# A change to a kernel

A Trainium2 kernel in raw Bass. Each change is traced through the code before it is run; then its result is given, and at the end why.

## The inputs

The reference program's inputs, by name, type and shape:

~~~text
x: float32 [3125, 256]
src: int32 [100000]
dst: int32 [100000]
edge_attr_3: float32 [100000, 3]
edge_attr_4: float32 [100000, 4]
edge_attr_8: float32 [100000, 8]
edge_weight: float32 [100000]
L0_gnn_W6: float32 [256, 256]
L0_gnn_b6: float32 [256]
L0_gnn_W7: float32 [256, 256]
L0_gnn_b7: float32 [256]
L0_gnn_Wp: float32 [256, 256]
L0_gnn_bp: float32 [256]
L1_gnn_w1_s: float32 [64, 64]
L1_gnn_w1_v: float32 [64, 64]
L1_gnn_wsc_s: float32 [64, 64]
L1_gnn_wsc_v: float32 [64, 64]
L1_gnn_w2_s: float32 [128, 64]
L1_gnn_w2_v: float32 [128, 64]
L1_gnn_fc_w1: float32 [8, 64]
L1_gnn_fc_w2: float32 [64, 64]
L1_gnn_fc_w3: float32 [64, 256]
L1_gnn_g_s: float32 [64]
L1_gnn_g_v: float32 [64]
L2_gnn_W: float32 [256, 256]
L2_gnn_a_src: float32 [8, 32]
L2_gnn_a_dst: float32 [8, 32]
L2_gnn_edge_W: float32 [256, 3]
L2_gnn_edge_b: float32 [256]
L2_gnn_bias: float32 [256]
L3_gnn_W: float32 [256, 256]
L3_gnn_b: float32 [256]
~~~

## The kernel

This version passes the check below. Parts that the changes do not touch are left out, as marked.

~~~python
from contextlib import ExitStack
import numpy as np
import concourse.bass as bass
from concourse import mybir
F32, I32, BF16 = mybir.dt.float32, mybir.dt.int32, mybir.dt.bfloat16
ALU, ACT, AX = mybir.AluOpType, mybir.ActivationFunctionType, mybir.AxisListType
def up(n, m):
    return -(-n // m) * m
P = 128
N, E, D = 3125, 100000, 256
NB = -(-N // P)
NPAD = NB * P
LAST = N - (NB - 1) * P
BJ = 16
EJ = up(-(-E // P), BJ)
EF = E - (P - 1) * EJ
PADS = EJ - EF
H, HD = 8, 32
MUL = 64
NCD = up((E + (P - 1) * NB) // P, 8)
GS = 2
NUS = up((E + (GS * P - 1) * NB) // (GS * P), 16)
NCS = NUS * GS
RD, RS = 8, 16
# ... lines 25 to 27 left out
TW = D + H
# ... lines 29 to 34 left out
    def n(self, k):
        return self.base + k
# ... lines 37 to 41 left out
    def s(self, c, ring):
        return self.sems[c % ring]
    def n(self, c, ring):
        return self.base[c % ring] + 16 * (c // ring + 1)
# ... lines 46 to 56 left out
def program(nc, t, out):
    with ExitStack() as ctx:
        v, a, pe, g, sp = nc.vector, nc.scalar, nc.tensor, nc.gpsimd, nc.sync
# ... lines 60 to 70 left out
        def dram(name, shape, dt=F32):
# ... lines 72 to 74 left out
        ps = [ctx.enter_context(nc.psum_tensor(f"bank{i}", [P, 512], F32))[:, :] for i in range(8)]
        rec_d_dram, rec_s_dram = dram("rec_d", (P * NCD + PADS, RD)), dram("rec_s", (P * NCS + PADS, RS))
# ... lines 77 to 82 left out
        din_dram = dram("din_dram", (NB, P))
# ... lines 84 to 87 left out
        ident, iota = sb("ident", P), sb("iota", P)
        lane = sb("lane", 1)
        rec_d = sb("rec_d_sb", NCD * RD)
        big = sb("big", NCS * RS)
        acc = sb("acc", 2 * NCD * H)
# ... lines 93 to 95 left out
        deg_d, deg_s = sb("deg_d", 2 * NB), sb("deg_s", 2 * NB)
# ... lines 97 to 104 left out
        def cut(buf, at, n, *dims):
            r = buf[:, at:at + n]
            if len(dims) == 2:
                r = r.rearrange("p (a b) -> p a b", a=dims[0])
            if len(dims) == 3:
                r = r.rearrange("p (a b c) -> p a b c", a=dims[0], b=dims[1])
            return r
# ... lines 112 to 119 left out
        def by_rank(table):
            rows_in = table.shape[0] - PADS
            return table[0:rows_in].rearrange("(p c) r -> p (c r)", p=P)
        v_step, a_step = signal("vector_step"), signal("scalar_step")
        def then_v(ins):
            ins.then_inc(v_step.s, 1)
            v_step.over(1)
            v.wait_ge(v_step.s, v_step.n(0))
        def drained(ins):
            v.drain()
# ... lines 130 to 134 left out
        def meet():
            for eng in (v, a, pe, g):
                eng.drain().then_inc(met.s, 1)
# ... lines 138 to 159 left out
        scattered_s, scattered_d, deg_kept = signal("scattered_s"), signal("scattered_d"), signal("degrees_kept")
# ... lines 161 to 203 left out
        earlier = ring[:, o:o + 4 * BJ]
# ... lines 205 to 225 left out
        ones, before = small[:, 0:P], small[:, P:2 * P]
# ... lines 227 to 239 left out
        DIN = 9600
        def prepare_pool():
# ... lines 242 to 248 left out
            g.memset(pad_s.rearrange("p (c r) -> p c r", r=RS)[:, :, S_SL], -1.0).then_inc(made.s, 1)
# ... lines 250 to 276 left out
        def load_lanes(buf, name, j0, nj, landed):
            for p0, part in lane_rows(name, j0, nj):
                sp.dma_start(buf[p0:p0 + part.shape[0], 0:part.shape[1]], part).then_inc(landed.s, 16)
        def prepare_sync():
# ... lines 281 to 287 left out
            sp.dma_start(rec_s_dram[0:P * NCS].rearrange("(p n c) r -> p n (c r)", p=P, n=RS),
                         rows(pad_s, RS, NCS)).then_inc(prefilled.s, 16)
# ... lines 290 to 298 left out
            sp.dma_start(key_dram[6 * P:EJ], turned_key[0:EJ - 6 * P, 6 * P:7 * P]).then_inc(key_out.s, 16)
            sp.wait_ge(key_out.s, 32)
            for b in range(NBATCH):
                if b >= 2:
                    sp.wait_ge(bcast_used.s, bcast_used.n(b - 1))
                sp.dma_start(bcast[b % 2].rearrange("p j e -> p (j e)"),
                             key_dram[b * BJ:(b + 1) * BJ].rearrange("(o j) p -> o (j p)", o=1)
                             .to_broadcast([P, BJ * P])).then_inc(bcast_in.s(b, 2), 16)
# ... lines 307 to 312 left out
        def prepare_scalar():
# ... lines 314 to 316 left out
            for part in range(QUARTERS):
                js = slice(part * EH, (part + 1) * EH)
                landed += 16 * 3 * (3 if part * EH < EF else 2)
                a.wait_ge(attrs_in.s, landed)
                a.copy(stage_s[:, js, S_SH:S_SH + 4], ea4_raw).then_inc(attrs_staged.s, 1)
                a.copy(stage_s[:, js, S_EA:S_EA + 8], ea8_raw).then_inc(attrs_staged.s, 1)
                a.copy(stage_d[:, js, D_EA:D_EA + 3], ea3_raw).then_inc(attrs_staged.s, 1)
                a.copy(stage_d[:, js, D_W], w_raw[:, js]).then_inc(attrs_staged.s, 1)
            for b in range(NBATCH):
                a.wait_ge(step_done.s, step_done.n(b + 1))
                a.copy(snap[b % 2].rearrange("p j k -> p (j k)"), ps[2 + b % 2][:, 0:(BJ + 1) * NB]
                       ).then_inc(prefix_kept.s, 1)
                for half in range(2):
                    ins = a.copy(lane_hot[b % 2][half].rearrange("p j e -> p (j e)"), hot_bank[half])
# ... lines 331 to 356 left out
        def rank_tensor(b):
# ... lines 358 to 363 left out
            pe.matmul(bank[:, 0:nk * NB].rearrange("p (j k) -> p j k", j=nk), ident, rows(carry, nk, NB),
# ... lines 365 to 371 left out
            for half in range(2):
                for q in range(HT):
                    ins = pe.transpose(hot_bank[half][:, q * P:(q + 1) * P], hot_lo[b % 2][:, half * HT + q, :],
# ... lines 375 to 384 left out
        def prepare_tensor():
# ... lines 386 to 388 left out
            for q in range(7):
                width = min(P, EJ - q * P)
                ins = pe.transpose(key_bank[q // 4][0:width, (q % 4) * P:(q % 4 + 1) * P],
                                   key_f[:, q * P:q * P + width], ident)
# ... lines 393 to 422 left out
        def block_starts_vector():
# ... lines 424 to 426 left out
            drained(v.tensor_scalar(base, firsts, float(GS * P), None, ALU.mult))
        def block_places_vector(b):
            js = slice(b * BJ, (b + 1) * BJ)
# ... lines 430 to 436 left out
            table_rows(0, js, b, NCS)
        def count_vector(k, b):
            js, hi = slice(b * BJ, (b + 1) * BJ), hot_hi[2 + k]
            v.tensor_tensor(cnt_lo[b % 2][k], rows(iota_p, BJ, P), lanes(key_lo[k][:, js], BJ, P), ALU.is_equal)
            drained(v.tensor_tensor(hi, rows(iota_p[:, 0:NB], BJ, NB), lanes(key_hi[k][:, js], BJ, NB), ALU.is_equal))
            v.tensor_tensor(cnt_w[b % 2][k], hi.rearrange("p j (o k) -> p j o k", o=1).to_broadcast([P, BJ, 4, NB]),
                            w_part[:, :, js].rearrange("p s (j o) -> p j s o", o=1).to_broadcast([P, BJ, 4, NB]),
# ... lines 444 to 448 left out
        def unit_starts(unit, counted_edges, ends):
            drained(v.tensor_scalar(units_i, counted_edges, float(unit - 1), None, ALU.add))
            drained(v.tensor_scalar(units_i, units_i, unit.bit_length() - 1, None, ALU.logical_shift_right))
            drained(v.tensor_copy(units, units_i))
            drained(v.tensor_tensor_scan(ends, units, zeros.to_broadcast([P, NB]), 0.0, ALU.add, ALU.add))
            drained(v.tensor_tensor(firsts, ends, units, ALU.subtract))
        def start_vector():
            drained(v.tensor_copy(nodes, deg_d_first[:, NB:2 * NB]))
            v.drain().then_inc(totals.s, 1)
            v.wait_ge(offsets_in.s, 1)
            unit_starts(P, ps[0][:, 5 * NB:6 * NB], ends_d)
            drained(v.tensor_scalar(start, firsts, float(P), None, ALU.mult))
            v.tensor_tensor(start, start, ps[0][:, 4 * NB:5 * NB], ALU.add).then_inc(start_ready.s, 1)
        def rank_vector(b):
            js = slice(b * BJ, (b + 1) * BJ)
# ... lines 464 to 475 left out
        def rows_vector(b):
            v.drain()
# ... lines 478 to 482 left out
            table_rows(1, slice(b * BJ, (b + 1) * BJ), b, NCD)
        def table_rows(k, js, b, chunks):
# ... lines 485 to 490 left out
            if padded < BJ:
                n = BJ - padded
                drained(v.tensor_scalar(place[:, 0:n], iota[:, 0:n], float(P * chunks + b * BJ + padded - EF), pad_lane,
                                       ALU.add, ALU.mult))
                drained(v.tensor_tensor(place_hi[:, padded:BJ], place_hi[:, padded:BJ], place[:, 0:n], ALU.add))
            v.scalar_tensor_tensor(out=row_of[k][:, js], in0=place_lo, scalar=float(chunks), in1=place_hi,
                                   op0=ALU.mult, op1=ALU.add).then_inc(rows_ready.s, 1)
        def bucket_numbers(nb, j, number, ends, out_i):
# ... lines 499 to 501 left out
            return v.tensor_scalar(out_i[:, 0:j], bucket_of[:, 0:j], float(nb - 1), None, ALU.min)
        def count_fields_vector():
# ... lines 504 to 517 left out
            v.drain().then_inc(fields_staged.s, 1)
        def prepare_vector():
            for buf in (src_i, dst_i):
                v.memset(buf[:, EF:EJ], 4095)
            v.memset(w_raw[:, EF:EJ], 0.0)
            v.drain().then_inc(consts.s, 1)
# ... lines 524 to 529 left out
            v.tensor_scalar(ident, iota, lane[:, 0:1], None, ALU.is_equal)
            v.tensor_scalar(before, iota, lane[:, 0:1], None, ALU.is_gt)
            v.tensor_scalar(at_or_behind, iota, lane[:, 0:1], -1.0, ALU.is_le, ALU.mult)
            v.tensor_scalar(pad_lane, lane, float(P - 1), None, ALU.is_equal)
# ... lines 534 to 536 left out
            v.drain().then_inc(consts.s, 1)
# ... lines 538 to 543 left out
            v.drain().then_inc(consts.s, 1)
# ... lines 545 to 548 left out
            v.drain().then_inc(fields_staged.s, 1)
            block_starts_vector()
            v.wait_ge(key_turned.s, 1)
            for q in range(7):
                width = min(P, EJ - q * P)
# ... lines 554 to 567 left out
                        count_vector(k, b - 2)
            v.wait_ge(counted_used.s, 2)
            degrees_vector(0, deg_s)
            degrees_vector(1, deg_d_first)
            start_vector()
            for b in range(NBATCH + 3):
                if b < NBATCH:
                    rank_vector(b)
                if b >= 3:
                    rows_vector(b - 3)
            v.wait_ge(number_made.s, 2)
            bucket_numbers(NB, JS, number_s, ends_s, bucket_i).then_inc(numbers_ready.s, 1)
            v.drain()
            bucket_numbers(NB, JD, number_d, ends_d, block_i).then_inc(numbers_ready.s, 1)
# ... lines 582 to 588 stand in the diff
        o += 2 * P
        h1 = cut(acc, o, 2 * 512, 2, 512)
# ... lines 591 to 605 stand in the diff
        rec_turned, rec_kept = signal("rec_turned"), signal("rec_kept")
        first_done, first_act = signal("first_done"), signal("first_act")
        second_done, second_act = signal("second_done"), signal("second_act")
        third_done, w_kept = signal("third_done"), signal("w_kept")
# ... lines 610 to 626 stand in the diff
                             t["L1_gnn_fc_w1"]).then_inc(fc_in.s, 16)
            for k in range(2):
                sp.dma_start(fc2[k * MUL:(k + 1) * MUL, k * MUL:(k + 1) * MUL],
                             t["L1_gnn_fc_w2"]).then_inc(fc_in.s, 16)
# ... lines 631 to 636 stand in the diff
                        sp.wait_ge(rec_turned.s, n - 2)
                        sp.wait_ge(w_kept.s, 8 * (n - 2))
                    sp.dma_start(rec_b[:, n % 3, :], by_rank(rec_s_dram)[:, n * P:(n + 1) * P]
                                 ).then_inc(rec_b_in.s(n, 3), 16)
                i = n - 2
                if i >= 0:
# ... lines 643 to 711 stand in the diff
                    i = c // 8
# ... lines 713 to 719 stand in the diff
                    a.wait_ge(third_done.s, c + 1)
                    if k == 0:
# ... lines 722 to 741 stand in the diff
        table_out, col_turned, col_kept = signal("table_out"), signal("col_turned"), signal("col_kept")
        col_product, col_ended = signal("col_product"), signal("col_ended")
        var_ready, root_ready = signal("var_ready"), signal("root_ready")
        table_ready, weights_in = signal("table_ready"), signal("weights_in")
        stats = ring[:, 5000:5000 + NB * 6].rearrange("p (b s) -> p b s", s=6)
        mv = ring[:, 5200:5200 + NB * 2].rearrange("p (b s) -> p b s", s=2)
        rstd = ring[:, 5300:5300 + NB]
        def root_scalar(buf):
            a.wait_ge(var_ready.s, var_ready.n(1))
            a.activation(buf, buf, ACT.Sqrt).then_inc(root_ready.s, 1)
            var_ready.over(1)
        def reciprocal_of_root(buf):
            v.wait_ge(root_ready.s, root_ready.n(1))
# ... lines 755 to 769 left out
        def write_table(table, view):
            sp.wait_ge(table_ready.s, table_ready.n(1))
            sp.dma_start(table.rearrange("(b p) k -> p b k", p=P), view).then_inc(table_out.s, 16)
            table_ready.over(1)
            table_out.over(16)
# ... lines 775 to 778 left out
        def linear_tensor(view, weight, width=D):
            for n in range(NB + 2):
                if n < NB:
                    if n >= 4:
                        pe.wait_ge(col_kept.s, col_kept.n(n - 3))
                    for k in range(2):
                        ins = pe.transpose(ps[n % 4][:, k * P:(k + 1) * P], view[:, n, k * P:(k + 1) * P], ident)
# ... lines 786 to 795 left out
        def linear_keep(b):
# ... lines 797 to 799 left out
            a.copy(turned[:, b % 4, :], ps[b % 4][:, 0:D]).then_inc(col_kept.s, 1)
# ... lines 801 to 813 left out
        x_zeroed, x_in, rec_in = signal("x_zeroed"), signal("x_in"), signal("rec_in")
        hot_made, din_picked, normed = signal("hot_made"), signal("din_picked"), signal("normed")
        norm_squared, norm_rooted = signal("norm_squared"), signal("norm_rooted")
        weighed, summed, added = signal("weighed"), signal("summed"), signal("added")
# ... lines 818 to 821 left out
        staged = cut(big, 0, NB * TW, NB, TW)
        acc0 = cut(acc, 0, NB * D, NB, D)
        xg = cut(big, NB * TW, RG * TW, RG, TW)
        onehot = cut(acc, NB * D, 16 * P, 16, P)
# ... lines 826 to 829 left out
        row_parts = [acc[:, NB * D + k * 3 * NT * P // 2:NB * D + (k + 1) * 3 * NT * P // 2].bitcast(BF16)
# ... lines 831 to 837 left out
        def rows_tensor():
            pe.wait_ge(rec_in.s, 16)
            for f, where in enumerate(row_fields):
                for g_i in range(NT):
                    c0 = last_chunk(g_i)
                    ins = pe.transpose(ps[2 * f + g_i // 4][:, g_i % 4 * P:(g_i % 4 + 1) * P],
                                       recd3[:, c0:c0 + P, where], ident)
                ins.then_inc(rows_turned.s, 1)
        def rows_vector_parts():
            for f in range(4):
# ... lines 848 to 862 left out
                v.drain().then_inc(rows_split.s, 1)
# ... lines 864 to 874 left out
        def first_sync():
# ... lines 876 to 881 left out
            sp.dma_start(rec_d, by_rank(rec_d_dram)).then_inc(rec_in.s, 16)
# ... lines 883 to 888 left out
        def first_pool():
            g.wait_ge(table_out.s, table_out.n(0))
            g.wait_ge(rec_in.s, 16)
            for c in range(NCD):
                if c >= RG and c % 2 == 0:
                    g.wait_ge(summed.s, summed.n((c - RG) // 2 + 1))
# ... lines 895 to 898 left out
        def first_vector():
# ... lines 900 to 905 left out
            v.wait_ge(rec_in.s, 16)
            rows_vector_parts()
            v.wait_ge(din_in.s, 16)
            blk1, blk2 = Numbers(v, regs_v, blk_d_row, NB - 1), Numbers(v, regs_v2, blk_d_row, NB - 1)
            for n in range(NCD + 24):
# ... lines 911 to 918 left out
                if 0 <= c < NCD:
# ... lines 920 to 924 left out
                    ins = v.tensor_tensor(picked[:, c % 8, :], dst_hot[i % 4][:, c % 8, :],
                                          acc[:, bass.ds(blk2.at(c) * P + DIN, P)], ALU.mult)
# ... lines 927 to 944 left out
                if c >= 0:
                    if c % 2 == 0:
                        v.wait_ge(summed.s, summed.n(c // 2 + 1))
                    if c >= 1:
                        v.wait_ge(added.s, added.n(c))
                    here = acc[:, bass.ds(blk1.at(c) * D, D)]
                    v.tensor_tensor(here, here, half_bank(c), ALU.add).then_inc(added.s, 1)
        def first_scalar():
            for n in range(NCD + 12):
# ... lines 954 to 960 left out
                if c >= 0:
# ... lines 962 to 965 left out
                    if c >= 16 and c % 2 == 0:
                        a.wait_ge(summed.s, summed.n(c // 2 - 7))
                    ins = a.mul(onehot[:, c % 16, :], dst_hot[c // 8 % 4][:, c % 8, :], norm[:, c:c + 1])
                    if c % 2 == 1:
                        ins.then_inc(weighed.s, 1)
        def half_bank(c):
            return ps[c // 2 % 8][:, c % 2 * D:c % 2 * D + D]
        def first_tensor():
            rows_tensor()
            pe.wait_ge(rows_split.s, 4)
            for c in range(NCD):
                pe.wait_ge(gathered.s(c, RG), gathered.n(c, RG))
                if c % 2 == 0:
                    pe.wait_ge(weighed.s, weighed.n(c // 2 + 1))
                    if c >= 16:
                        pe.wait_ge(added.s, added.n(c - 14))
                pe.matmul(half_bank(c), onehot[:, c % 16, :], xg[:, c % RG, 0:D], start=True, stop=True)
                if c % 2 == 1:
                    pe.drain().then_inc(summed.s, 1)
        first_sync()
        first_pool()
        first_vector()
        first_scalar()
        first_tensor()
        gathered.over(NCD, RG)
        weighed.over(NCD // 2)
# ... lines 992 to 1006 stand in the diff
        hg = cut(ring, 0, R2 * D, R2, D)
        hot20 = cut(acc, NB * D, 20 * P, 20, P)
        def gather_pool(slot, table, index, count, ring_len):
            g.wait_ge(table_out.s, table_out.n(0))
            for c in range(count):
                if c >= ring_len and c % 2 == 0:
                    g.wait_ge(summed.s, summed.n((c - ring_len) // 2 + 1))
                g.indirect_dma_start(
                    out=slot[:, c % ring_len, :], out_offset=None, in_=table,
                    in_offset=bass.IndirectOffsetOnAxis(ap=index(c), axis=0)).then_inc(gathered.s(c, ring_len), 16)
# ... lines 1017 to 1023 stand in the diff
                    ins = v.tensor_scalar(hot20[:, n % 20, :], iota, recd3[:, n, D_DL:D_DL + 1], norm[:, n:n + 1],
# ... lines 1025 to 1059 stand in the diff
            load(wsc[:, MUL:2 * MUL], t["L1_gnn_wsc_v"])
            load(w2[:, 0:MUL], t["L1_gnn_w2_s"])
# ... lines 1062 to 1071 stand in the diff
        added.over(NCD // 2)
        meet()
        h7 = acc0
        linear_tensor(acc0, w7)
        linear_scalar()
        then_v(relu_bias_vector(h7, b7))
        linear_over()
        meet()
        def residual_vector():
            for b in range(NB):
                v.wait_ge(col_product.s, col_product.n(b + 1))
                v.tensor_tensor(x3[:, b, :], x3[:, b, :], ps[4 + b % 4][:, 0:D], ALU.add).then_inc(col_ended.s, 1)
                v.wait_ge(col_ended.s, col_ended.n(b + 1))
                ins = v.tensor_tensor(x3[:, b, :], x3[:, b, :], bp, ALU.add)
# ... lines 1086 to 1093 left out
        acc1 = cut(acc, 0, NB * 512, NB, 512)
        turned1 = cut(ring, 0, 1024, 2, 512)
        neg_sl = norm[:, 0:NCS]
        keys_kept = signal("keys_kept")
        def vector_parts(bank, b):
            for q in range(4):
                part = x3[:, b, 0:MUL] if q == 0 else x3[:, b, MUL + q - 1:4 * MUL:3]
                ins = pe.transpose(bank[0:MUL, q * P:(q + 1) * P], part, ident)
# ... lines 1102 to 1123 left out
        def y_scalar():
            for b in range(NB):
# ... lines 1126 to 1128 left out
                a.copy(turned1[0:MUL, b % 2, :], ps[b % 2][0:MUL, :]).then_inc(col_kept.s, 1)
        def y_vector():
            v.wait_ge(rec_in.s, 32)
# ... lines 1132 to 1141 left out
            v.drain().then_inc(table_ready.s, 1)
# ... lines 1143 to 1148 left out
        v.wait_ge(table_out.s, table_out.n(0))
# ... lines 1150 to 1160 left out
        assert o <= ring.shape[1]
# ... lines 1162 to 1169 left out
        wq_in = again(fc_in, 16 * 18)
        def third_sync():
# ... lines 1172 to 1178 left out
            for c in range(NCS):
# ... lines 1180 to 1187 left out
        def third_pool():
            for n in range(NCS + 6):
                if n < NCS:
# ... lines 1191 to 1200 left out
        def third_scalar():
            a.wait_ge(keys_kept.s, 1)
            for n in range(NCS + 7):
                c = n - 7
                if c >= 0:
# ... lines 1206 to 1209 left out
                    for d in range(3):
                        ins = a.mul(dots[:, c % 2, d * MUL:(d + 1) * MUL], vectors[:, d * MUL:(d + 1) * MUL],
# ... lines 1212 to 1214 left out
                if 0 <= c < NCS:
                    i, hot = c // 4, oh1[c // 4 % 2]
                    if c % 4 == 0 and i >= 2:
                        a.wait_ge(summed.s, summed.n(4 * i - 4))
                    ins = a.activation(hot[:, c % 4, :], iota, ACT.Abs, bias=neg_sl[:, c:c + 1])
                    if c % 4 == 3:
                        then_a(ins)
                        a.activation(hot, hot, ACT.Relu, bias=1.0, scale=-1.0).then_inc(hot_made.s, 1)
        def third_vector():
            then_v(v.memset(acc, 0.0))
            blk = Numbers(v, regs_v, blk_s_row, NB - 1)
            for n in range(NCS + 3):
                c = n
                if c < NCS:
# ... lines 1229 to 1234 left out
                    if c >= 2:
                        v.wait_ge(summed.s, summed.n(c - 1))
# ... lines 1237 to 1245 left out
                if c >= 0 and c % GS == GS - 1:
                    u = c // GS
                    v.wait_ge(summed.s, summed.n(c + 1))
                    if u >= 1:
                        v.wait_ge(added.s, added.n(u))
                    here = acc[:, bass.ds(blk.at(u) * 512, 512)]
                    v.tensor_tensor(here, here, ps[6 + u % 2], ALU.add).then_inc(added.s, 1)
        def third_tensor():
            for c in range(NCS):
# ... lines 1255 to 1261 left out
                if c % GS == 0 and u >= 2:
                    pe.wait_ge(added.s, added.n(u - 1))
                pe.matmul(ps[6 + u % 2], oh1[c // 4 % 2][:, c % 4, :], mid[:, c % 2, 0:512],
                          start=(c % GS == 0), stop=(c % GS == GS - 1)).then_inc(summed.s, 1)
# ... lines 1266 to 1271 left out
        gathered.over(NCS, RY)
        w_rows_in.over(NCS, W1)
        summed.over(NCS)
        added.over(NUS)
        hot_made.over(NCS // 4)
        meet()
        o1 = cut(big, 0, NB * D, NB, D)
# ... lines 1279 to 1282 left out
        def output_tensor():
            for n in range(NB + 1):
                if n < NB:
                    if n >= 2:
                        pe.wait_ge(col_kept.s, col_kept.n(n - 1))
                    for q in range(4):
                        at1 = 3 * P if q == 0 else (q - 1) * P
                        pe.transpose(ps[4 * (n % 2)][:, q * P:(q + 1) * P], acc1[:, n, at1:at1 + P], ident)
# ... lines 1291 to 1300 left out
        def output_scalar():
            root_scalar(dn)
            for n in range(NB + 2):
                if n < NB:
# ... lines 1305 to 1307 left out
                    a.copy(turned_a[:, n % 2, :], ps[4 * (n % 2)])
                    a.copy(turned_x[0:MUL, n % 2, :], ps[4 * (n % 2) + 1][0:MUL, :]).then_inc(col_kept.s, 1)
# ... lines 1310 to 1320 left out
        def output_vector():
            v.tensor_scalar(dn, deg_s[:, NB:2 * NB], 1.0, None, ALU.max).then_inc(var_ready.s, 1)
            reciprocal_of_root(dn)
            then_v(v.tensor_scalar(dn, dn, float(1.0 / np.sqrt(2.0 * MUL)), None, ALU.mult))
# ... lines 1325 to 1353 left out
        alpha, amax = cut(acc, 0, NCD * H, NCD, H), cut(acc, NCD * H, NCD * H, NCD, H)
        source = cut(acc, 0, NB * TW, NB, TW)
        big_b = big.bitcast(BF16)
# ... lines 1357 to 1360 left out
        hmask, cmask, h_of = big[:, o:o + H], big[:, o + H:o + H + 16], big[:, o + 24:o + 24 + P]
        o += 24 + P
        amat = cut(big, o + 4, 32, 2, 16)
        first_lane, last_lane, ones_row = (big[:, o + 36 + k:o + 37 + k] for k in range(3))
        assert o + 39 <= big.shape[1]
        wexp = wts[:, 1280:1280 + P].bitcast(BF16)
        step = wts[:, 1408:1408 + P]
# ... lines 1368 to 1412 left out
        def attention_scalar():
            for n in range(NB + 3):
# ... lines 1415 to 1417 left out
                if b >= 0:
                    a.wait_ge(col_product.s, col_product.n(b + 1))
                    a.copy(source[:, b, :], ps[4 + b % 4][:, 0:TW])
                    a.copy(heads[:, b, 0, :], ps[4 + b % 4][:, H:LW2]).then_inc(source_kept.s, 1)
            a.drain().then_inc(table_ready.s, 1)
            a.wait_ge(ends_spread.s, ends_spread.n(1))
            for k, buf in enumerate((first_bc, last_bc)):
                for half in range(2):
                    a.copy(buf[:, half * CH:(half + 1) * CH], ps[2 * k + half][:, 0:CH]).then_inc(ends_kept.s, 1)
        def attention_vector():
# ... lines 1428 to 1433 left out
            v.drain().then_inc(ends_flags.s, 1)
# ... lines 1435 to 1441 left out
            v.drain().then_inc(amat_made.s, 1)
# ... lines 1443 to 1447 left out
            v.drain().then_inc(att_kept.s, 1)
# ... lines 1449 to 1468 left out
        def attention_constants_vector():
# ... lines 1470 to 1472 left out
            v.drain()
            for edges in ea_t:
                ins = v.tensor_scalar(edges, edges, ones_row, None, ALU.add)
            v.drain().then_inc(edges_cleared.s, 1)
# ... lines 1477 to 1495 left out
            v.drain().then_inc(consts_made.s, 1)
# ... lines 1497 to 1507 left out
        both = cut(ring, o, 2 * P, 2, P)
# ... lines 1509 to 1533 left out
        v.wait_ge(table_out.s, table_out.n(0))
# ... lines 1535 to 1566 left out
        def logits_tensor():
            blk = Numbers(pe, regs_t, blk_d_row, NB - 1)
            pe.wait_ge(consts_made.s, consts_made.n(1))
            for n in range(NCD + 24):
# ... lines 1571 to 1596 left out
                for i in range(NBT):
                    end = min(16 * i + 15, NCD - 1)
                    parts = in_batch(i) * H
                    if n == end + 4:
# ... lines 1601 to 1603 left out
                        pe.transpose(ps[5][0:parts, 0:P], alpha[:, 16 * i:16 * i + parts // H, :]
                                     .rearrange("p c h -> p (c h)"), ident).then_inc(logits_turned.s, 1)
# ... lines 1606 to 1613 left out
        def logits_scalar():
            a.wait_ge(consts_made.s, consts_made.n(1))
            for n in range(NCD + 16):
# ... lines 1617 to 1622 left out
                for i in range(NBT):
# ... lines 1624 to 1631 left out
                    if n == min(16 * i + 6, NCD + 1):
# ... lines 1633 to 1635 left out
                        a.copy(turns[0:parts, i % 2, 0:P], ps[6][0:parts, 0:P]).then_inc(turns_kept.s, 1)
# ... lines 1637 to 1649 left out
        def logits_vector():
# ... lines 1651 to 1657 left out
            for n in range(NCD + 16):
# ... lines 1659 to 1671 left out
                if 0 <= c < NCD:
                    v.drain()
                    v.tensor_reduce(reds[:, c % 32, :], prod3[:, c % 3, :].rearrange("p (h d) -> p h d", h=H), AX.X,
                                    ALU.add)
                for i in range(NBT):
                    end = min(16 * i + 15, NCD - 1)
                    parts = in_batch(i) * H
                    if n == end + 2:
                        here = alpha[:, 16 * i:end + 1, :]
                        r0 = 16 * (i % 2)
                        v.drain()
# ... lines 1683 to 1685 left out
                    if n == end + 8:
                        v.wait_ge(logits_turned.s, logits_turned.n(i + 1))
                        v.wait_ge(turns_kept.s, turns_kept.n(i + 1))
                        if i >= 1:
                            v.drain()
                        v.tensor_tensor_scan(forth[0:parts, :], turns[0:parts, i % 2, 0:P], ps[5][0:parts, 0:P], -BIG,
                                             ALU.add, ALU.max).then_inc(maxed.s, 1)
                        v.drain()
# ... lines 1694 to 1732 left out
        def weighted_rows(eng, c):
            eng.wait_ge(exps.s, exps.n(c // 4 + 1))
            eng.wait_ge(spill.s(c, RB), spill.n(c, RB))
            if c >= 8:
                eng.wait_ge(summed.s, summed.n(c - 7))
# ... lines 1738 to 1743 left out
        def sums_scalar():
            a.copy(ident_b3, ident)
            a.copy(away_b[:, 0, :], off_first).then_inc(aways_made.s, 1)
            for n in range(NCD + 6):
                if n < NCD and n % 4 == 0:
                    i, hot = n // 4, oh3[n // 4 % OH3]
                    if i >= OH3:
                        a.wait_ge(summed.s, summed.n(4 * (i - OH3) + 4))
# ... lines 1752 to 1754 left out
                    a.activation(hot, hot, ACT.Relu, bias=1.0, scale=-1.0).then_inc(hot_made.s, 1)
                c = n - 6
                if c >= 0 and c % 4 == 3:
                    i = c // 4
                    a.wait_ge(lowered.s, lowered.n(1 if 4 * i + 4 <= CH else 2))
                    if i >= 2:
                        a.wait_ge(summed.s, summed.n(4 * i - 4))
# ... lines 1762 to 1766 left out
        def sums_tensor():
# ... lines 1768 to 1771 left out
            for k in range(4 * H):
                half, h, reach = k // (2 * H), k // 2 % H, (fwd, bwd)[k % 2]
# ... lines 1774 to 1776 left out
                pe.matmul(ps[k % 8][:, 0:CH], lanes(ident[0:H, h:h + 1], 1, P)[:, 0, :],
                          reach[:, half * CH:(half + 1) * CH], start=False, stop=True).then_inc(carry_spread.s, 1)
            pe.wait_ge(carry_used.s, carry_used.n(4 * H))
            pe.wait_ge(accs_zeroed.s, accs_zeroed.n(1))
            for c in range(NCD):
                pe.wait_ge(hot_made.s, hot_made.n(c // 4 + 1))
                pe.wait_ge(msgs_v.s, msgs_v.n(c + 1))
                if c >= 8:
                    pe.wait_ge(added.s, added.n(c - 7))
                pe.matmul(ps[c % 8][:, 0:TW], oh3[c // 4 % OH3][:, c % 4, :], msg[:, c % 8, :],
                          start=True, stop=True).then_inc(summed.s, 1)
        def carry_vector():
# ... lines 1789 to 1794 left out
            v.drain().then_inc(carried.s, 1)
            k = 0
            for half in range(2):
                cs = slice(half * CH, (half + 1) * CH)
                for h in range(H):
                    for _ in range(2):
# ... lines 1801 to 1803 left out
                        v.drain()
                        k += 1
                v.tensor_tensor(alpha[:, cs, :], alpha[:, cs, :], amax[:, cs, :], ALU.subtract).then_inc(lowered.s, 1)
        def sums_vector():
            blk = Numbers(v, regs_v, blk_d_row, NB - 1)
            v.wait_ge(accs_zeroed.s, accs_zeroed.n(1))
            for n in range(NCD + 4):
# ... lines 1811 to 1814 left out
                if c >= 0:
                    v.wait_ge(summed.s, summed.n(c + 1))
                    if c >= 1:
                        v.wait_ge(added.s, added.n(c))
                    here = big[:, bass.ds(blk.at(c) * TW, TW)]
                    v.tensor_tensor(here, here, ps[c % 8][:, 0:TW], ALU.add).then_inc(added.s, 1)
            v.wait_ge(added.s, added.n(NCD))
# ... lines 1822 to 1853 left out
        def scaled_vector():
            v.tensor_scalar(dinv, deg_d[:, NB:2 * NB], 1.0, None, ALU.add).then_inc(var_ready.s, 1)
# ... lines 1856 to 1864 left out
        def fourth_vector():
            blk = Numbers(v, regs_v, blk_s_row, NB - 1)
            for n in range(NCS + 16):
                if n < NCS:
                    if n >= 20 and n % 2 == 0:
                        v.wait_ge(summed.s, summed.n(n // 2 - 9))
# ... lines 1871 to 1874 left out
                if u >= 0 and n % 2 == 1:
                    v.wait_ge(summed.s, summed.n(u + 1))
                    if u >= 1:
                        v.drain()
                    here = acc[:, bass.ds(blk.at(u) * D, D)]
                    v.tensor_tensor(here, here, ps[u % 8][:, 0:D], ALU.add).then_inc(added.s, 1)
        def fourth_tensor():
            for c in range(NCS):
                u = c // 2
                pe.wait_ge(gathered.s(c, R4), gathered.n(c, R4))
                if c % 2 == 0:
                    pe.wait_ge(hot_made.s, hot_made.n(u + 1))
                    if u >= 8:
                        pe.wait_ge(added.s, added.n(u - 7))
                pe.matmul(ps[u % 8][:, 0:D], oh20[:, c % 20, :], sg[:, c % R4, :],
                          start=(c % 2 == 0), stop=(c % 2 == 1))
                if c % 2 == 1:
                    pe.drain().then_inc(summed.s, 1)
        def end_vector():
            v.wait_ge(added.s, added.n(NUS))
# ... lines 1895 to 1900 left out
            v.drain().then_inc(table_ready.s, 1)
# ... lines 1902 to 1917 left out
        v.wait_ge(table_out.s, table_out.n(0))
# ... lines 1919 to 1947 left out
~~~

## The check

Each version is built for the chip and then run in the instruction-level simulator with its race detector on. The run must end, and the outputs must be finite and agree with the reference within bounds. A version can fail by a data race, a semaphore race, a deadlock, NaN or inf, wrong values, a read of memory that it has not written, or a refusal by the build. The simulator fills memory that was never written with NaN and refuses most reads of bytes that still belong to an earlier tile. The race detector takes semaphore waits and drains, with what follows from them, as order. Queue order serves between TensorE's matmuls and transposes, except in the row-tile case below; on another engine it does not order a compute instruction's write after an earlier compute instruction's read, whatever the distance. It also counts as data races, when nothing orders them, two engines on one PSUM bank and 32-partition quadrant, reads included; two matmuls from different row tiles of one tiling mode into one bank and quadrant; and two Pool instructions in which different Q7 cores both read or both write the same 16 partitions, the cores being counted from each operand's start partition. A wait on an engine's compute instruction covers its earlier compute instructions. Most reads of SBUF or PSUM bytes last written under another tensor's name are refused, padding included.

## Change 1, to the kernel above

~~~diff
--- before.py
+++ after.py
@@ -582,7 +582,9 @@
             v.drain()
             v.tensor_copy(deg_d, deg_d_first)
             v.drain().then_inc(deg_kept.s, 1)
-        o = 0
+        RW = 16
+        w_out = cut(big, 0, RW * D, RW, D)
+        o = NB * D + 20 * P
         rec_b = cut(acc, o, 3 * P, 3, P)
         o += 3 * P
         rec_t = cut(acc, o, 2 * P, 2, P)
@@ -591,15 +593,14 @@
         o += 2 * 512
         h2 = cut(acc, o, 2 * 512, 2, 512)
         o += 2 * 512
-        RW = 16
-        w_out = cut(acc, o, RW * D, RW, D)
-        o += RW * D
         fc1 = cut(acc, o, 512, 4, P)
         o += 512
         fc2, fc3 = acc[:, o:o + P], acc[:, o + P:o + P + D]
         o += P + D
-        assert o <= DIN
+        assert o <= acc.shape[1]
         fc_all = acc[:, o - 512 - P - D:o]
+        turned_bank, first_bank, second_bank = ps[4][:, 0:P], ps[4], ps[4]
+        third_bank = [ps[5 + c][:, 0:D] for c in range(3)]
         din_t, din_row = ring[0:NB, 5200:5200 + P], acc[:, DIN:DIN + NPAD]
         fc_zeroed, fc_in, fc_scaled = signal("fc_zeroed"), signal("fc_in"), signal("fc_scaled")
         rec_b_in, w_stored = slots("rec_b_in", 3), slots("w_stored", 2)
@@ -610,17 +611,20 @@
         din_turned, din_ready = signal("din_turned"), signal("din_ready")
         din_out, din_in = signal("din_out"), signal("din_in")
         NG = NCS // 8
-        def mlp_vector():
-            v.wait_ge(scattered_s.s, 16 * EJ)
-            v.memset(fc_all, 0.0).then_inc(fc_zeroed.s, 1)
-            v.wait_ge(fc_in.s, 16 * 18)
-            then_v(v.tensor_scalar(fc3, fc3, 0.125, None, ALU.mult))
-            v.tensor_scalar(fc3[:, 2 * MUL:3 * MUL], fc3[:, 2 * MUL:3 * MUL], 0.5773502691896258, None,
-                            ALU.mult).then_inc(fc_scaled.s, 1)
+        def din_vector():
             v.wait_ge(din_turned.s, 1)
             v.tensor_copy(din_t, ps[4][0:NB, 0:P]).then_inc(din_ready.s, 1)
-        def mlp_sync():
+        def din_sync():
             sp.wait_ge(scattered_s.s, 16 * EJ)
+            sp.wait_ge(din_ready.s, 1)
+            sp.dma_start(din_dram, din_t).then_inc(din_out.s, 16)
+            sp.wait_ge(din_out.s, 16)
+            sp.dma_start(din_row, din_dram.rearrange("(o b) p -> o (b p)", o=1).to_broadcast([P, NPAD])
+                         ).then_inc(din_in.s, 16)
+        def din_tensor():
+            pe.wait_ge(deg_kept.s, 1)
+            pe.transpose(ps[4][0:NB, 0:P], deg_d[:, 0:NB], ident).then_inc(din_turned.s, 1)
+        def mlp_weights_sync():
             sp.wait_ge(fc_zeroed.s, 1)
             for k in range(8):
                 sp.dma_start(fc1[k * RS + S_EA:k * RS + S_EA + 8, k // 2, (k % 2) * MUL:(k % 2) * MUL + MUL],
@@ -631,6 +635,12 @@
                 for to, part in enumerate((2, 0, 3, 1)):
                     sp.dma_start(fc3[k * MUL:(k + 1) * MUL, to * MUL:(to + 1) * MUL],
                                  t["L1_gnn_fc_w3"][:, part * MUL:(part + 1) * MUL]).then_inc(fc_in.s, 16)
+        def mlp_weights_vector():
+            v.wait_ge(fc_in.s, 16 * 18)
+            then_v(v.tensor_scalar(fc3, fc3, 0.125, None, ALU.mult))
+            v.tensor_scalar(fc3[:, 2 * MUL:3 * MUL], fc3[:, 2 * MUL:3 * MUL], 0.5773502691896258, None,
+                            ALU.mult).then_inc(fc_scaled.s, 1)
+        def mlp_sync():
             for n in range(NG + 2):
                 if n < NG:
                     if n >= 3:
@@ -643,69 +653,54 @@
                     sp.wait_ge(w_kept.s, 8 * (i + 1))
                     sp.dma_start(weights_dram[8 * i:8 * i + 8].rearrange("c p k -> p c k"),
                                  w_out[:, 8 * (i % 2):8 * (i % 2) + 8, :]).then_inc(w_stored.s(i, 2), 16)
-            sp.wait_ge(din_ready.s, 1)
-            sp.dma_start(din_dram, din_t).then_inc(din_out.s, 16)
-            sp.wait_ge(din_out.s, 16)
-            sp.dma_start(din_row, din_dram.rearrange("(o b) p -> o (b p)", o=1).to_broadcast([P, NPAD])
-                         ).then_inc(din_in.s, 16)
-        def mlp_tensor():
-            pe.wait_ge(deg_kept.s, 1)
-            pe.wait_ge(fc_scaled.s, 1)
-            for n in range(8 * NG + 14):
-                i = n // 8
-                c = n - 5
-                if c >= 0 and c % 8 == 0 and c // 8 < NG:
-                    i = c // 8
-                    pe.wait_ge(rec_b_in.s(i, 3), rec_b_in.n(i, 3))
-                    if i >= 1:
-                        pe.wait_ge(rec_kept.s, i)
-                    pe.transpose(ps[0][:, 0:P], rec_b[:, i % 3, :], ident).then_inc(rec_turned.s, 1)
-                c = n - 7
-                if c >= 0 and c % 8 == 0 and c // 8 < NG:
-                    i = c // 8
-                    pe.wait_ge(rec_kept.s, i + 1)
-                    if i >= 1:
-                        pe.wait_ge(first_act.s, i)
-                    for j in range(4):
-                        ins = pe.matmul(ps[1][:, j * P:(j + 1) * P], fc1[:, j, :], rec_t[:, i % 2, :],
-                                        start=True, stop=True)
-                    ins.then_inc(first_done.s, 1)
-                c = n - 10
-                if c >= 0 and c % 8 == 0 and c // 8 < NG:
-                    i = c // 8
-                    pe.wait_ge(first_act.s, i + 1)
-                    if i >= 1:
-                        pe.wait_ge(second_act.s, i)
-                    pe.matmul(ps[4], fc2, h1[:, i % 2, :], start=True, stop=True).then_inc(second_done.s, 1)
-                c = n - 14
-                if 0 <= c < NCS:
-                    i, k = c // 8, c % 8
-                    half = slice((k % 2) * MUL, (k % 2) * MUL + MUL)
-                    if k == 0:
-                        pe.wait_ge(second_act.s, i + 1)
-                    if c >= 3:
-                        pe.wait_ge(w_kept.s, c - 2)
-                    pe.matmul(ps[5 + c % 3][:, 0:D], h2[half, i % 2, (k // 2) * P:(k // 2) * P + P],
-                              fc3[half, :], start=True, stop=True).then_inc(third_done.s, 1)
-            pe.wait_ge(deg_kept.s, 1)
-            pe.wait_ge(second_act.s, NG)
-            pe.transpose(ps[4][0:NB, 0:P], deg_d[:, 0:NB], ident).then_inc(din_turned.s, 1)
+        MLP_STEPS = 8 * NG + 14
+        def mlp_tensor_step(n):
+            c = n - 5
+            if c >= 0 and c % 8 == 0 and c // 8 < NG:
+                i = c // 8
+                pe.wait_ge(rec_b_in.s(i, 3), rec_b_in.n(i, 3))
+                if i >= 1:
+                    pe.wait_ge(second_act.s, i)
+                pe.transpose(turned_bank, rec_b[:, i % 3, :], ident).then_inc(rec_turned.s, 1)
+            c = n - 7
+            if c >= 0 and c % 8 == 0 and c // 8 < NG:
+                i = c // 8
+                pe.wait_ge(rec_kept.s, i + 1)
+                for j in range(4):
+                    ins = pe.matmul(first_bank[:, j * P:(j + 1) * P], fc1[:, j, :], rec_t[:, i % 2, :],
+                                    start=True, stop=True)
+                ins.then_inc(first_done.s, 1)
+            c = n - 10
+            if c >= 0 and c % 8 == 0 and c // 8 < NG:
+                i = c // 8
+                pe.wait_ge(first_act.s, i + 1)
+                pe.matmul(second_bank, fc2, h1[:, i % 2, :], start=True, stop=True).then_inc(second_done.s, 1)
+            c = n - 14
+            if 0 <= c < NCS:
+                i, k = c // 8, c % 8
+                half = slice((k % 2) * MUL, (k % 2) * MUL + MUL)
+                if k == 0:
+                    pe.wait_ge(second_act.s, i + 1)
+                if c >= 3:
+                    pe.wait_ge(w_kept.s, c - 2)
+                pe.matmul(third_bank[c % 3], h2[half, i % 2, (k // 2) * P:(k // 2) * P + P],
+                          fc3[half, :], start=True, stop=True).then_inc(third_done.s, 1)
         def mlp_scalar():
-            for n in range(8 * NG + 14):
+            for n in range(MLP_STEPS):
                 c = n - 5
                 if c >= 0 and c % 8 == 0 and c // 8 < NG:
                     i = c // 8
                     a.wait_ge(rec_turned.s, i + 1)
                     if i >= 2:
                         a.wait_ge(first_done.s, i - 1)
-                    a.copy(rec_t[:, i % 2, :], ps[0][:, 0:P]).then_inc(rec_kept.s, 1)
+                    a.copy(rec_t[:, i % 2, :], turned_bank).then_inc(rec_kept.s, 1)
                 c = n - 7
                 if c >= 0 and c % 8 == 0 and c // 8 < NG:
                     i = c // 8
                     a.wait_ge(first_done.s, i + 1)
                     if i >= 2:
                         a.wait_ge(second_done.s, i - 1)
-                    a.activation(h1[:, i % 2, :], ps[1], ACT.Silu, scale=float(1.0 / np.sqrt(8.0))
+                    a.activation(h1[:, i % 2, :], first_bank, ACT.Silu, scale=float(1.0 / np.sqrt(8.0))
                                  ).then_inc(first_act.s, 1)
                 c = n - 10
                 if c >= 0 and c % 8 == 0 and c // 8 < NG:
@@ -713,7 +708,7 @@
                     a.wait_ge(second_done.s, i + 1)
                     if i >= 2:
                         a.wait_ge(third_done.s, 8 * (i - 1))
-                    a.activation(h2[:, i % 2, :], ps[4], ACT.Silu, scale=0.125).then_inc(second_act.s, 1)
+                    a.activation(h2[:, i % 2, :], second_bank, ACT.Silu, scale=0.125).then_inc(second_act.s, 1)
                 c = n - 14
                 if 0 <= c < NCS:
                     i, k = c // 8, c % 8
@@ -722,20 +717,18 @@
                         a.wait_ge(rec_b_in.s(i, 3), rec_b_in.n(i, 3))
                         if i >= 2:
                             a.wait_ge(w_stored.s(i, 2), w_stored.n(i, 2) - 16)
-                    a.mul(w_out[:, c % RW, 0:2 * MUL], ps[5 + c % 3][:, 0:2 * MUL],
+                    a.mul(w_out[:, c % RW, 0:2 * MUL], third_bank[c % 3][:, 0:2 * MUL],
                           rec_b[:, i % 3, k * RS + S_SH:k * RS + S_SH + 1])
-                    a.copy(w_out[:, c % RW, 2 * MUL:D], ps[5 + c % 3][:, 2 * MUL:D]).then_inc(w_kept.s, 1)
+                    a.copy(w_out[:, c % RW, 2 * MUL:D], third_bank[c % 3][:, 2 * MUL:D]).then_inc(w_kept.s, 1)
         prepare_pool()
         prepare_sync()
         prepare_scalar()
         prepare_tensor()
         prepare_vector()
-        mlp_vector()
-        mlp_sync()
-        mlp_tensor()
-        mlp_scalar()
-        v.wait_ge(w_stored.s(NG - 2, 2), w_stored.n(NG - 2, 2))
-        v.wait_ge(w_stored.s(NG - 1, 2), w_stored.n(NG - 1, 2))
+        din_vector()
+        din_sync()
+        din_tensor()
+        v.wait_ge(scattered_s.s, 16 * EJ)
         v.wait_ge(scattered_d.s, 16 * EJ)
         v.wait_ge(numbers_in.s, 32)
         meet()
@@ -992,15 +985,18 @@
         summed.over(NCD // 2)
         added.over(NCD)
         meet()
-        h6 = cut(big, 0, NB * D, NB, D)
+        h6 = cut(big, RW * D, NB * D, NB, D)
         def h6_vector():
             v.wait_ge(weights_in.s, weights_in.n(0))
             relu_bias_vector(h6, b6).then_inc(table_ready.s, 1)
         pe.wait_ge(weights_in.s, weights_in.n(0))
         linear_tensor(acc0, w6)
         linear_scalar()
+        v.memset(fc_all, 0.0).then_inc(fc_zeroed.s, 1)
+        mlp_weights_sync()
         h6_vector()
         linear_over()
+        mlp_weights_vector()
         write_table(h6_table, h6)
         meet()
         R2 = 22
@@ -1017,7 +1013,7 @@
         def second_vector():
             then_v(v.memset(acc0, 0.0))
             blk = Numbers(v, regs_v, blk_d_row, NB - 1)
-            for n in range(NCD + 16):
+            for n in range(NCD + 8):
                 if n < NCD:
                     if n >= 20 and n % 2 == 0:
                         v.wait_ge(summed.s, summed.n(n // 2 - 9))
@@ -1025,35 +1021,40 @@
                                           ALU.is_equal, ALU.mult)
                     if n % 2 == 1:
                         ins.then_inc(weighed.s, 1)
-                c = n - 16
+                c = n - 8
                 if c >= 0:
                     if c % 2 == 0:
                         v.wait_ge(summed.s, summed.n(c // 2 + 1))
                     if c >= 1:
                         v.drain()
                     here = acc[:, bass.ds(blk.at(c) * D, D)]
-                    ins = v.tensor_tensor(here, here, half_bank(c), ALU.add)
+                    ins = v.tensor_tensor(here, here, quarter_bank(c), ALU.add)
                     if c % 2 == 1:
                         ins.then_inc(added.s, 1)
+        def quarter_bank(c):
+            return ps[c // 2 % 4][:, c % 2 * D:c % 2 * D + D]
         def second_tensor():
+            pe.wait_ge(fc_scaled.s, 1)
+            step = 0
             for c in range(NCD):
+                while step * NCD < (c + 1) * MLP_STEPS:
+                    mlp_tensor_step(step)
+                    step += 1
                 p = c // 2
                 pe.wait_ge(gathered.s(c, R2), gathered.n(c, R2))
                 if c % 2 == 0:
                     pe.wait_ge(weighed.s, weighed.n(p + 1))
-                    if p >= 8:
-                        pe.wait_ge(added.s, added.n(p - 7))
-                pe.matmul(half_bank(c), hot20[:, c % 20, :], hg[:, c % R2, :], start=True, stop=True)
+                    if p >= 4:
+                        pe.wait_ge(added.s, added.n(p - 3))
+                ins = pe.matmul(quarter_bank(c), hot20[:, c % 20, :], hg[:, c % R2, :], start=True, stop=True)
                 if c % 2 == 1:
-                    pe.drain().then_inc(summed.s, 1)
+                    ins.then_inc(summed.s, 1)
         recs3 = cut(big, 0, NCS * RS, NCS, RS)
         w1 = wts[0:MUL, 0:2 * MUL]
         wsc = wts[0:MUL, 128:128 + 2 * MUL]
         w2 = wts[:, 256:256 + 2 * MUL]
         gain_s, gain_v = wts[:, 384:384 + MUL], wts[:, 448:448 + MUL]
         def second_sync():
-            sp.wait_ge(table_out.s, table_out.n(0))
-            sp.dma_start(big[:, 0:NCS * RS], by_rank(rec_s_dram)).then_inc(rec_in.s, 16)
             load(w1[:, 0:MUL], t["L1_gnn_w1_s"])
             load(w1[:, MUL:2 * MUL], t["L1_gnn_w1_v"])
             load(wsc[:, 0:MUL], t["L1_gnn_wsc_s"])
@@ -1062,10 +1063,16 @@
             load(w2[:, MUL:2 * MUL], t["L1_gnn_w2_v"])
             load(gain_s, everywhere("L1_gnn_g_s", MUL))
             load(gain_v, everywhere("L1_gnn_g_v", MUL))
+            mlp_sync()
+            sp.wait_ge(table_out.s, table_out.n(0))
+            sp.wait_ge(w_stored.s(NG - 2, 2), w_stored.n(NG - 2, 2))
+            sp.wait_ge(w_stored.s(NG - 1, 2), w_stored.n(NG - 1, 2))
+            sp.dma_start(big[:, 0:NCS * RS], by_rank(rec_s_dram)).then_inc(rec_in.s, 16)
         second_sync()
         gather_pool(hg, h6_table, lambda c: recd3i[:, c, D_IDX:D_IDX + 1], NCD, R2)
         second_vector()
         second_tensor()
+        mlp_scalar()
         gathered.over(NCD, R2)
         weighed.over(NCD // 2)
         summed.over(NCD // 2)
~~~

### Trace

1. The hunks in order.
- Hunk 1: `w_out` moves to `big[0:4096]`. The MLP buffers in `acc` start at `NB*D + 20*P`.
- Hunk 2: the assert becomes `acc.shape[1]`. Turned, first and second results all use `ps[4]`, and third uses `ps[5..7]`.
- Hunks 3 to 5: the din functions are split out. The fc weights get their own functions. `mlp_tensor` becomes `mlp_tensor_step`, with changed waits.
- Hunks 6 and 7: `mlp_scalar` uses the new bank names. The prepare phase runs only the din functions, and the `w_stored` waits go.
- Hunk 8: `h6` moves to `big[4096:]`. The `fc_all` memset and the weight loads join the h6 phase.
- Hunks 9 and 10: `second_vector` lags by 8 and uses banks 0 to 3. MLP steps are interleaved in `second_tensor`, and `pe.drain()` is replaced by `ins.then_inc`.
- Hunk 11: the `rec_s` load into `big` moves behind `mlp_sync`, and `mlp_scalar` joins the phase.

2. Sizes. NB = 25 and EJ = 784. NCD = up(103175//128 = 806, 8) = 808. NUS = up(106375//256 = 415, 16) = 416, so NCS = 832, NG = 104 and MLP_STEPS = 846. `acc` has 2·808·8 = 12928 columns and `big` has 13312.
In `acc`, o starts at 6400 + 2560 = 8960. `rec_b` is 8960 to 9344, `rec_t` to 9600, `h1` to 10624, `h2` to 11648, `fc1` to 12160, `fc2` to 12288 and `fc3` to 12544. This is at most 12928, so the assert holds. `hot20` is 6400 to 8960 and does not overlap. `h6` is 4096 to 10496 in `big`, which fits beside `w_out`.

3. `din_row` is `acc[9600:12800]`, which now overlaps `h1`, `h2` and `fc_all` (11648 to 12544). Is it dead before they are written? Its printed reader is `first_vector` (`blk2.at(c) * P + DIN`), behind `v.wait_ge(din_in.s, 16)`. The `meet()` after `added.over(NCD)` drains the vector engine before the memset. The fc DMAs follow `sp.wait_ge(fc_zeroed.s, 1)`. `onehot` (6400 to 8448) and `row_parts` belong to that same earlier phase, and the same `meet()` closes them.

4. The din path in the prepare phase. `din_tensor` waits for `deg_kept`, which the vector engine raises at the end of `prepare_vector`. `din_vector` then waits for `din_turned`, and `din_sync` waits for `din_ready`. The chain has no cycle.
The write to `din_row` keeps `sp.wait_ge(scattered_s.s, 16 * EJ)`, the guard that the old MLP writes into `acc` carried.
Two accesses now happen earlier than before: the PE write of `ps[4]` and the vector write of `din_t = ring[0:NB, 5200:5328]`. The old `mlp_tensor` wrote `ps[4]` behind `deg_kept` and `fc_scaled`, and `fc_scaled` implied `scattered_s`. Now only `deg_kept` precedes them.
`deg_kept` is the last step of `prepare_vector`. It follows `number_made` and all ranking batches, and it sits on a drain, so the vector reads of the banks are complete.
What else occupies `ring` near 5200 and `ps[4]` in this phase is in lines left out.

5. The h6 phase. The memset comes before `h6_vector` on the vector queue and depends on nothing there. On sync, `mlp_weights_sync` waits for `fc_zeroed` and issues 8 + 2 + 8 = 18 DMAs, which matches `16 * 18`. `write_table` follows.
`mlp_weights_vector` waits for `fc_in` at 288, and sync reaches those DMAs before it waits on `table_ready`. `then_v` orders the two scalings of `fc3`. `pe.wait_ge(fc_scaled.s, 1)` at the head of `second_tensor` therefore covers `fc1`, `fc2` and `fc3`.

6. Bank 4, shared by three stages. The PE steps for group i are transpose T at n = 8i+5, F at 8i+7, S at 8i+10, and the third matmuls at 8i+14 to 8i+21. Is a PE write ever free to meet a scalar read?
- T(i) waits for `second_act >= i`, which is the activation of S(i−1). That instruction also covers the earlier scalar reads.
- The copy waits for `rec_turned >= i+1`.
- F(i) waits for `rec_kept >= i+1`, which is that copy.
- The activation waits for `first_done >= i+1`.
- S(i) waits for `first_act >= i+1`.
- The activation waits for `second_done >= i+1`.

In issue order S(0) is at 10 and T(1) at 13. S(102) is at 826 and T(103) at 829. The removed waits `first_act >= i` and `second_act >= i` are implied by T(i)'s wait. All matmuls have `start=True`. The four F matmuls write disjoint columns and do not accumulate. The chain is fully serial.

7. Banks 5 to 7. The third matmuls alternate `half` between partitions 0 to 63 and 64 to 127, which are different row tiles. Chunks c and c+3 share a bank and have opposite halves. `pe.wait_ge(w_kept.s, c - 2)` means that chunk c−3 was copied, and that copy waited on `third_done >= c−2`. This orders both the scalar read and the cross-tile pair. Bank 4 and banks 0 to 3 take only full-row matmuls.

8. Banks 0 to 3. Pair p uses bank p%4. The PE waits for `added.n(p-3)`, meaning pairs 0 to p−4 were added, so p = 4 waits for pair 0. `added` rises on the odd add and covers the even one. The vector engine waits for `summed.n(c//2+1)` before it reads either half.
`summed` now sits on the odd matmul. The Trainium skill, "TensorE: Matmul & The Clock Gate", states that matmuls start and end in program order, so the even one is covered, along with its reads of `hg` and `hot20`.

9. Can the shorter lag deadlock? The add of chunk c is issued at vector trip c+8. `weighed` for pair p is raised at trip 2p+1.
PE pair p needs add 2p−7, issued at trip 2p+1, and that add needs only `summed` of pair p−4. The add of 2p at trip 2p+8 needs pair p, whose inputs came at trip 2p+1. The last trip is 815, with c = 807. At c = 807 the while loop runs until step·808 ≥ 808·846, so all 846 steps are issued, and the last has c = 831.

10. Sync, scalar and PE in the MLP.
- Load n waits for `rec_turned >= n−2` and `w_kept >= 8(n−2)`. For n = 3 this needs chunk 7 (step 21), and the PE first needs load 3 at step 29.
- Store i follows load i+2 and waits for `w_kept >= 8(i+1)`.
- The scalar engine at group i needs store i−2. That store is issued after load i, whose waits concern groups up to i−3.

The gathers on Pool wait only for `table_out` and for `summed` of earlier pairs. No cycle forms.

11. `big`. `w_out` overlaps `staged` from the first phase. Its table write completed before `first_pool` gathered (`table_out`), and two `meet()` calls follow.
The `rec_s` load covers 0 to 13312. It waits for `table_out` (the `h6` store) and for both last `w_stored` slots. Those stores waited for `w_kept >= 832`, so every scalar write of `w_out` is covered.
The reader `y_vector` waits for `rec_in >= 32`. `weights_dram` is complete before sync issues the loads of `third_sync`. The body of `load`, and the place where `wq_in = again(fc_in, 16 * 18)` is used, are left out.

12. Weighing. No printed line leaves a fault. The riskiest new access is the transpose into `ps[4]` after the previous group's second activation, closed by `pe.wait_ge(second_act.s, i)`. The earlier din accesses rest on `deg_kept` and partly on unprinted layout, so a data race there is the remaining risk. The version should pass.

Verdict before the run: it passes the check (chance of passing: 77 in 100).

### Result

The version passed the check. It also gave the right result on a Trainium2 chip.

## Why change 1 passed

A near version failed with a data race:

~~~text
PsumBankConflict: PSUM bank conflict (core 0): PE WRITE(bank6) and the earlier Activation READ(bank6) both use PSUM bank 6, partitions 0-31, and nothing orders them: the earlier instruction is Activation instruction #1103 and engine PE is only synchronized with Activation instructions through #1101.
Prior Instruction I-60135 : ACT TensorCopy out=[dt.float32@big_set+128:[[13312, 128], [1, 128]]] in=[dt.float32@bank6_set+128:[[512, 128], [1, 128]]]  update:S[w_kept]++1
[cut]
~~~

From that version to this one (the hunks that bear on the fault; 2 others are left out):

~~~diff
--- before.py
+++ after.py
@@ -600,6 +600,6 @@
         assert o <= acc.shape[1]
         fc_all = acc[:, o - 512 - P - D:o]
-        turned_bank, first_bank, second_bank = ps[4][:, 0:P], ps[4], ps[5]
-        third_bank = [ps[6 + c % 2][:, c // 2 * D:c // 2 * D + D] for c in range(4)]
+        turned_bank, first_bank, second_bank = ps[4][:, 0:P], ps[4], ps[4]
+        third_bank = [ps[5 + c][:, 0:D] for c in range(3)]
         din_t, din_row = ring[0:NB, 5200:5200 + P], acc[:, DIN:DIN + NPAD]
         fc_zeroed, fc_in, fc_scaled = signal("fc_zeroed"), signal("fc_in"), signal("fc_scaled")
@@ -684,7 +682,7 @@
                 if k == 0:
                     pe.wait_ge(second_act.s, i + 1)
-                if c >= 4:
-                    pe.wait_ge(w_kept.s, c - 3)
-                pe.matmul(third_bank[c % 4], h2[half, i % 2, (k // 2) * P:(k // 2) * P + P],
+                if c >= 3:
+                    pe.wait_ge(w_kept.s, c - 2)
+                pe.matmul(third_bank[c % 3], h2[half, i % 2, (k // 2) * P:(k // 2) * P + P],
                           fc3[half, :], start=True, stop=True).then_inc(third_done.s, 1)
         def mlp_scalar():
@@ -720,7 +718,7 @@
                         if i >= 2:
                             a.wait_ge(w_stored.s(i, 2), w_stored.n(i, 2) - 16)
-                    a.mul(w_out[:, c % RW, 0:2 * MUL], third_bank[c % 4][:, 0:2 * MUL],
+                    a.mul(w_out[:, c % RW, 0:2 * MUL], third_bank[c % 3][:, 0:2 * MUL],
                           rec_b[:, i % 3, k * RS + S_SH:k * RS + S_SH + 1])
-                    a.copy(w_out[:, c % RW, 2 * MUL:D], third_bank[c % 4][:, 2 * MUL:D]).then_inc(w_kept.s, 1)
+                    a.copy(w_out[:, c % RW, 2 * MUL:D], third_bank[c % 3][:, 2 * MUL:D]).then_inc(w_kept.s, 1)
         prepare_pool()
         prepare_sync()
~~~

The change moves the MLP into the second aggregation phase. Banks 0 to 3 go to `quarter_bank`, so only four banks remain for the MLP. The weakest place is the third stage, where the PE writes a bank that the scalar engine drains.

The rule, from the message and from the Trainium skill, "PSUM — Partial Sum Buffer", is that two engines must not use one bank and quadrant unordered, even at different columns.

The near version packed four slots into two banks with `ps[6 + c % 2][:, c // 2 * D:c // 2 * D + D]`, so chunks c and c−2 shared a bank. Its `pe.wait_ge(w_kept.s, c - 3)` covers only the copy of chunk c−4. The message shows a PE write of bank6 against I-60135, the copy that raises `w_kept`. That copy reads bank6 at +128 and writes `big` at +128, which fits chunk 0. Each chunk has two scalar instructions, and the gap from #1101 to #1103 is two. The PE write is likely chunk 2, which has no `w_kept` wait under `if c >= 4`.

Here `third_bank = [ps[5 + c][:, 0:D] for c in range(3)]` gives each slot a whole bank. `pe.wait_ge(w_kept.s, c - 2)` covers chunk c−3, the previous user of that bank.

The trace in hindsight. One line of step 11 is false as written: only the last store (i = 103) waited for `w_kept >= 832`, while store 102 waited for 824. Its conclusion still holds through the last store. Step 7 decided it: chunks c and c+3 share a bank, and `pe.wait_ge(w_kept.s, c - 2)` orders the scalar read. Step 6 correctly closed the triple use of `ps[4]` with `pe.wait_ge(second_act.s, i)`. Step 12 ranked that transpose as the riskiest access, while the near version broke in the third stage. Step 4 rested on left-out lines for `ring` near 5200 and `ps[4]`. Step 11 rested on the unprinted body of `load` and the unprinted use of `wq_in`. The pass shows that the race detector found nothing there, and the chip run gave the right result.

To carry over. When a ring of matmul outputs is repacked into fewer PSUM banks, find the previous user of the same bank, not of the same columns. Check that the PE's wait covers that user's last read by another engine, including the first trips that the `if` guard skips.
